# Chunk-decay reference point in the attention stage, and how the carry factor between the two chunks of a sequence is built and applied

A Trainium2 kernel in raw Bass, reviewed for correctness before it was run.

## The reference

~~~python
import numpy as np
import jax
import jax.numpy as jnp
def _softmax(x, axis=-1):
    return jax.nn.softmax(x, axis=axis)
def _gelu(x):
    return jax.nn.gelu(x, approximate=True)
def _silu(x):
    return jax.nn.silu(x)
def _sigmoid(x):
    return jax.nn.sigmoid(x)
def _layernorm(x, axis=-1, eps=1e-05):
    m = jnp.mean(x, axis=axis, keepdims=True)
    v = jnp.var(x, axis=axis, keepdims=True)
    return (x - m) / jnp.sqrt(v + eps)
def _scatter_add(tgt, idx, src, axis=0):
    return tgt.at[idx].add(src)
def _segment_sum(src, seg, n):
    return jax.ops.segment_sum(src, seg, n)
kernel_name = 'mk_audio_tower_d1_tok_audfeat256_r4_bad35e'
def setup_inputs(seed: int=0):
    np.random.seed(seed)
    _w = jnp.asarray
    def _rec_inputs():
        import jax
        import jax.numpy as jnp
        _rk = jax.random.key(seed)
        x = jax.random.uniform(jax.random.fold_in(_rk, 1), (64, 4, 256), jnp.float32, 0.0, 0.999986)
        return x
    x = _rec_inputs()
    def _L0_tok_setup():
        import jax, jax.numpy as jnp
        import numpy as np
        T = 8
        key = jax.random.key(seed)
        ks = jax.random.split(key, 9)
        bs, dims, L, d = (16, 4, 512, 64)
        x = jax.random.uniform(ks[0], (bs, dims, L), dtype=jnp.float32)
        s_in = 1.0 / np.sqrt(dims)
        s_d = 1.0 / np.sqrt(d)
        W1 = jax.random.uniform(ks[1], (d, dims), minval=-s_in, maxval=s_in, dtype=jnp.float32)
        b1 = jax.random.uniform(ks[2], (d,), minval=-s_in, maxval=s_in, dtype=jnp.float32)
        W2 = jax.random.uniform(ks[3], (d, d), minval=-s_d, maxval=s_d, dtype=jnp.float32)
        b2 = jax.random.uniform(ks[4], (d,), minval=-s_d, maxval=s_d, dtype=jnp.float32)
        W3 = jax.random.uniform(ks[5], (d, dims), minval=-s_in, maxval=s_in, dtype=jnp.float32)
        b3 = jax.random.uniform(ks[6], (d,), minval=-s_in, maxval=s_in, dtype=jnp.float32)
        W4 = jax.random.uniform(ks[7], (d, d), minval=-s_d, maxval=s_d, dtype=jnp.float32)
        b4 = jax.random.uniform(ks[8], (d,), minval=-s_d, maxval=s_d, dtype=jnp.float32)
        return dict(x=x, W1=W1, b1=b1, W2=W2, b2=b2, W3=W3, b3=b3, W4=W4, b4=b4)
    _L0_tok_all = _L0_tok_setup()
    _L0_tok_in = {k: v for k, v in _L0_tok_all.items() if k in ('W1', 'b1', 'W2', 'b2', 'W3', 'b3', 'W4', 'b4')}
    del _L0_tok_all
    def _L0_attn_setup():
        import jax, jax.numpy as jnp
        import numpy as np
        def softcap(x, a=10.0):
            return a * jnp.tanh(x / a)
        key = jax.random.key(seed)
        B, T, D = (4, 512, 64)
        ks = jax.random.split(key, 5)
        w = lambda k, s: jax.random.normal(k, s, dtype=jnp.float32) * 0.02
        return {'x': jax.random.normal(ks[0], (B, T, D), dtype=jnp.float32), 'Wq': w(ks[1], (D, D)), 'bq': jnp.zeros((D,), jnp.float32), 'Wk': w(ks[2], (D, D)), 'bk': jnp.zeros((D,), jnp.float32), 'Wv': w(ks[3], (D, D)), 'bv': jnp.zeros((D,), jnp.float32), 'Wg': w(ks[4], (D, 3 * D)), 'bg': jnp.zeros((3 * D,), jnp.float32), 'input_bias': -jnp.ones((D,), jnp.float32), 'norm_scale': jnp.ones((D,), jnp.float32)}
    _L0_attn_all = _L0_attn_setup()
    _L0_attn_in = {k: v for k, v in _L0_attn_all.items() if k in ('Wq', 'bq', 'Wk', 'bk', 'Wv', 'bv', 'Wg', 'bg', 'input_bias', 'norm_scale')}
    del _L0_attn_all
    def _L0_ffn_setup():
        import jax, jax.numpy as jnp
        import numpy as np
        BN_EPS = 0.001
        def _bn(h, g, b, m, v):
            return g * (h - m) * jax.lax.rsqrt(v + BN_EPS) + b
        key = jax.random.key(seed)
        ks = jax.random.split(key, 8)
        B, F, Df = (64, 64, 64)
        E, H, D = (8, 64, 64)
        s1 = 1.0 / np.sqrt(Df)
        s2 = 1.0 / np.sqrt(H)
        return {'x': jax.random.normal(ks[0], (B, F, Df), jnp.float32), 'Wr': jax.random.normal(ks[1], (Df, E), jnp.float32) * s1, 'br': jnp.zeros((E,), jnp.float32), 'W1': jax.random.normal(ks[2], (E, Df, H), jnp.float32) * s1, 'b1': jnp.zeros((E, H), jnp.float32), 'g1': jnp.ones((E, H), jnp.float32), 'be1': jnp.zeros((E, H), jnp.float32), 'm1': jnp.zeros((E, H), jnp.float32), 'v1': jnp.ones((E, H), jnp.float32), 'W2': jax.random.normal(ks[3], (E, H, H), jnp.float32) * s2, 'b2': jnp.zeros((E, H), jnp.float32), 'g2': jnp.ones((E, H), jnp.float32), 'be2': jnp.zeros((E, H), jnp.float32), 'm2': jnp.zeros((E, H), jnp.float32), 'v2': jnp.ones((E, H), jnp.float32), 'Wo': jax.random.normal(ks[4], (E, H, D), jnp.float32) * s2, 'bo': jnp.zeros((E, D), jnp.float32)}
    _L0_ffn_all = _L0_ffn_setup()
    _L0_ffn_in = {k: v for k, v in _L0_ffn_all.items() if k in ('Wr', 'br', 'W1', 'b1', 'g1', 'be1', 'm1', 'v1', 'W2', 'b2', 'g2', 'be2', 'm2', 'v2', 'Wo', 'bo')}
    del _L0_ffn_all
    return {'x': x, 'L0_tok_W1': _L0_tok_in['W1'], 'L0_tok_b1': _L0_tok_in['b1'], 'L0_tok_W2': _L0_tok_in['W2'], 'L0_tok_b2': _L0_tok_in['b2'], 'L0_tok_W3': _L0_tok_in['W3'], 'L0_tok_b3': _L0_tok_in['b3'], 'L0_tok_W4': _L0_tok_in['W4'], 'L0_tok_b4': _L0_tok_in['b4'], 'L0_attn_Wq': _L0_attn_in['Wq'], 'L0_attn_bq': _L0_attn_in['bq'], 'L0_attn_Wk': _L0_attn_in['Wk'], 'L0_attn_bk': _L0_attn_in['bk'], 'L0_attn_Wv': _L0_attn_in['Wv'], 'L0_attn_bv': _L0_attn_in['bv'], 'L0_attn_Wg': _L0_attn_in['Wg'], 'L0_attn_bg': _L0_attn_in['bg'], 'L0_attn_input_bias': _L0_attn_in['input_bias'], 'L0_attn_norm_scale': _L0_attn_in['norm_scale'], 'L0_ffn_Wr': _L0_ffn_in['Wr'], 'L0_ffn_br': _L0_ffn_in['br'], 'L0_ffn_W1': _L0_ffn_in['W1'], 'L0_ffn_b1': _L0_ffn_in['b1'], 'L0_ffn_g1': _L0_ffn_in['g1'], 'L0_ffn_be1': _L0_ffn_in['be1'], 'L0_ffn_m1': _L0_ffn_in['m1'], 'L0_ffn_v1': _L0_ffn_in['v1'], 'L0_ffn_W2': _L0_ffn_in['W2'], 'L0_ffn_b2': _L0_ffn_in['b2'], 'L0_ffn_g2': _L0_ffn_in['g2'], 'L0_ffn_be2': _L0_ffn_in['be2'], 'L0_ffn_m2': _L0_ffn_in['m2'], 'L0_ffn_v2': _L0_ffn_in['v2'], 'L0_ffn_Wo': _L0_ffn_in['Wo'], 'L0_ffn_bo': _L0_ffn_in['bo']}
def reference(x, L0_tok_W1, L0_tok_b1, L0_tok_W2, L0_tok_b2, L0_tok_W3, L0_tok_b3, L0_tok_W4, L0_tok_b4, L0_attn_Wq, L0_attn_bq, L0_attn_Wk, L0_attn_bk, L0_attn_Wv, L0_attn_bv, L0_attn_Wg, L0_attn_bg, L0_attn_input_bias, L0_attn_norm_scale, L0_ffn_Wr, L0_ffn_br, L0_ffn_W1, L0_ffn_b1, L0_ffn_g1, L0_ffn_be1, L0_ffn_m1, L0_ffn_v1, L0_ffn_W2, L0_ffn_b2, L0_ffn_g2, L0_ffn_be2, L0_ffn_m2, L0_ffn_v2, L0_ffn_Wo, L0_ffn_bo):
    import jax
    import jax.numpy as jnp
    def _L0_tok_ref(x, W1, b1, W2, b2, W3, b3, W4, b4):
        import jax, jax.numpy as jnp
        import numpy as np
        T = 8
        a = jnp.einsum('bdl,od->blo', x, W1) + b1
        bs, L, d = a.shape
        zcol = jnp.zeros((bs, 1, d), a.dtype)
        shift_r = lambda v: jnp.concatenate([zcol, v[:, :-1]], axis=1)
        shift_l = lambda v: jnp.concatenate([v[:, 1:], zcol], axis=1)
        up = jnp.zeros_like(a)
        down = jnp.zeros_like(a)
        for _ in range(T):
            up = jax.nn.relu(a + shift_r(up) @ W2.T + b2)
            down = jax.nn.relu(a + shift_l(down) @ W2.T + b2)
        c = jnp.einsum('bdl,od->blo', x, W3) + b3
        miu = jax.nn.relu(c + (shift_r(up) @ W4.T + b4) + (shift_l(down) @ W4.T + b4))
        return miu
    def _L0_attn_ref(x, Wq, bq, Wk, bk, Wv, bv, Wg, bg, input_bias, norm_scale):
        import jax, jax.numpy as jnp
        import numpy as np
        def softcap(x, a=10.0):
            return a * jnp.tanh(x / a)
        B, T, D = x.shape
        inv_sqrt_d = 1.0 / jnp.sqrt(jnp.asarray(D, jnp.float32))
        q = x @ Wq + bq
        k = (x @ Wk + bk) * inv_sqrt_d
        v = x @ Wv + bv
        gates = x @ Wg + bg
        i_pre, f_pre, o_pre = jnp.split(gates, 3, axis=-1)
        log_i = softcap(i_pre + input_bias)
        log_f = -jax.nn.softplus(f_pre)
        def step(carry, inp):
            M, n, m = carry
            qt, kt, vt, li, lf, op = inp
            m_next = jnp.maximum(lf + m, li)
            i_s = jnp.exp(li - m_next)
            f_s = jnp.exp(lf + m - m_next)
            M = f_s[:, :, None] * M + i_s[:, :, None] * (vt[:, :, None] * kt[:, None, :])
            n = f_s * n + i_s * kt
            h_raw = jnp.einsum('bij,bj->bi', M, qt)
            denom = jnp.maximum(jnp.abs(jnp.einsum('bi,bi->b', n, qt))[:, None], 1e-06)
            h = jax.nn.sigmoid(op) * (h_raw / denom)
            return ((M, n, m_next), h)
        M0 = jnp.zeros((B, D, D), jnp.float32)
        n0 = jnp.zeros((B, D), jnp.float32)
        m0 = jnp.zeros((B, D), jnp.float32)
        xs = tuple((jnp.swapaxes(a, 0, 1) for a in (q, k, v, log_i, log_f, o_pre)))
        _, hs = jax.lax.scan(step, (M0, n0, m0), xs)
        out = jnp.swapaxes(hs, 0, 1)
        rms = jnp.sqrt(jnp.mean(out * out, axis=-1, keepdims=True) + 1e-08)
        return out / rms * norm_scale
    def _L0_ffn_ref(x, Wr, br, W1, b1, g1, be1, m1, v1, W2, b2, g2, be2, m2, v2, Wo, bo):
        import jax, jax.numpy as jnp
        import numpy as np
        BN_EPS = 0.001
        def _bn(h, g, b, m, v):
            return g * (h - m) * jax.lax.rsqrt(v + BN_EPS) + b
        feat = jnp.mean(x, axis=0)
        w = jax.nn.softmax(feat @ Wr + br, axis=-1)
        h = jnp.einsum('bfd,edh->bfeh', x, W1) + b1
        h = jax.nn.relu(_bn(h, g1, be1, m1, v1))
        h = jnp.einsum('bfeh,ehk->bfek', h, W2) + b2
        h = jax.nn.relu(_bn(h, g2, be2, m2, v2))
        y = jnp.einsum('bfeh,ehd->bfed', h, Wo) + bo
        return jnp.einsum('bfed,fe->bfd', y, w)
    h = _L0_tok_ref(x, L0_tok_W1, L0_tok_b1, L0_tok_W2, L0_tok_b2, L0_tok_W3, L0_tok_b3, L0_tok_W4, L0_tok_b4)
    h = h + _L0_attn_ref(_layernorm(h, axis=-1), L0_attn_Wq, L0_attn_bq, L0_attn_Wk, L0_attn_bk, L0_attn_Wv, L0_attn_bv, L0_attn_Wg, L0_attn_bg, L0_attn_input_bias, L0_attn_norm_scale)
    h = h + _L0_ffn_ref(_layernorm(h, axis=-1), L0_ffn_Wr, L0_ffn_br, L0_ffn_W1, L0_ffn_b1, L0_ffn_g1, L0_ffn_be1, L0_ffn_m1, L0_ffn_v1, L0_ffn_W2, L0_ffn_b2, L0_ffn_g2, L0_ffn_be2, L0_ffn_m2, L0_ffn_v2, L0_ffn_Wo, L0_ffn_bo)
    return h
_drawn_inputs = setup_inputs
def setup_inputs(seed=0):
    import zlib
    import numpy as np
    out = dict(_drawn_inputs(seed))
    spreads = {'L0_attn_bq': (0.0, 0.1),
     'L0_attn_bk': (0.0, 0.1),
     'L0_attn_bv': (0.0, 0.1),
     'L0_attn_bg': (0.0, 0.1),
     'L0_attn_input_bias': (-1.0, 0.6),
     'L0_attn_norm_scale': (1.0, 0.2),
     'L0_ffn_br': (0.0, 0.585),
     'L0_ffn_b1': (0.0, 0.402),
     'L0_ffn_g1': (1.0, 0.2),
     'L0_ffn_be1': (0.0, 0.339),
     'L0_ffn_m1': (0.0, 0.361),
     'L0_ffn_v1': (1.0, 0.6),
     'L0_ffn_b2': (0.0, 0.293),
     'L0_ffn_g2': (1.0, 0.2),
     'L0_ffn_be2': (0.0, 0.291),
     'L0_ffn_m2': (0.0, 0.273),
     'L0_ffn_v2': (1.0, 0.6),
     'L0_ffn_bo': (0.0, 0.1)}
    factors = {}
    for name, (base, spread) in spreads.items():
        noise = np.random.default_rng([zlib.crc32(name.encode()), seed]).standard_normal(out[name].shape)
        drawn = base * np.exp(spread * noise) if base else spread * noise
        out[name] = jnp.asarray(drawn.astype(out[name].dtype))
    for name, factor in factors.items():
        out[name] = (out[name] * factor).astype(out[name].dtype)
    return out
~~~

## The kernel before

This version passed the check below.

Parts that the change does not touch are left out, as marked.

~~~python
from contextlib import ExitStack
import concourse.bass as bass
from concourse import mybir
F32 = mybir.dt.float32
ALU = mybir.AluOpType
ACT = mybir.ActivationFunctionType
AX_X = mybir.AxisListType.X
P = 128
D = 64
T = 256
NB = 64
GB = 8
SB = GB // 2
G = NB // GB
PC = SB * T
HC = PC // 2
C = 128
LAYERS = 8
E = 8
EP = E // 2
UW = T + 1
FC = 512
NFC = NB // 2 * T // FC
TOK_EPS, RMS_EPS, BN_EPS = 1e-5, 1e-8, 1e-3
ROWS = ["tok_b1", "tok_b2", "tok_b3", "tok_b4", "bq", "bk", "bv", "bgi", "bgf", "bgo", "input_bias", "norm_scale"]
BN_ROWS = ["b1", "g1", "be1", "m1", "v1", "b2", "g2", "be2", "m2", "v2"]
NR = len(BN_ROWS) * EP + len(ROWS)
def build(nc, x, tok_W1, tok_b1, tok_W2, tok_b2, tok_W3, tok_b3, tok_W4, tok_b4, Wq, bq, Wk, bk, Wv, bv,
          Wg, bg, input_bias, norm_scale, Wr, br, W1, b1, g1, be1, m1, v1, W2, b2, g2, be2, m2, v2, Wo, bo, out):
    with ExitStack() as ctx:
        def sb(name, shape):
            return ctx.enter_context(nc.sbuf_tensor(name, shape, F32))
        def sem(name):
            return ctx.enter_context(nc.semaphore(name))
        ident = sb("ident", [P, P])
        mean_mat = sb("mean_mat", [P, P])
        center_mat = sb("center_mat", [P, P])
        sum_mat = sb("sum_mat", [P, P])
        causal = sb("causal", [P, 3 * C])
        rows = sb("rows", [NR, P])
        cols = sb("cols", [P, NR])
        wac = sb("wac", [4, P])
        w2_raw = sb("w2_raw", [P, P])
        w4_raw = sb("w4_raw", [D, P])
        w2T = sb("w2T", [P, P])
        w4T = sb("w4T", [P, D])
        wproj = sb("wproj", [P, 6, P])
        fw1 = sb("fw1", [P, 2, EP, P])
# ... lines 49 to 53 left out
        bo_w = sb("bo_w", [E, P])
        col2 = sb("col2", [P, 8])
        bn_s = sb("bn_s", [P, 2, EP])
        bn_t = sb("bn_t", [P, 2, EP])
        HH = sb("HH", [P, NB // 2 * T])
        XN2 = sb("XN2", [P, NB // 2 * T])
        feat = sb("feat", [P, T])
        decay_ends = sb("decay_ends", [P, G * GB])
        X = sb("X", [4, GB * T])
        A = sb("A", [P, GB * T])
        CT = sb("CT", [P, PC])
        Z = sb("Z", [P, GB * T])
        U = sb("U", [P, GB * UW])
        UF = sb("UF", [P, GB * UW])
        SQ = sb("SQ", [P, PC])
        XC = sb("XC", [P, PC])
        RS_FS = sb("RS_FS", [P, PC])
        LF = sb("LF", [P, PC])
        LI = sb("LI", [P, PC])
        K_NN = sb("K_NN", [P, PC])
        KZ = sb("KZ", [P, 2, PC])
        Q = sb("Q", [P, PC])
        V = sb("V", [P, PC])
        EO = sb("EO", [P, PC])
        M = sb("M", [P, SB * UW])
        IS_HR = sb("IS_HR", [P, PC])
        NC_ = sb("NC_", [P, PC])
        ND = sb("ND", [P, PC])
        UT = sb("UT", [P, PC])
        AT = sb("AT", [P, GB, 3 * C])
        lam = sb("lam", [P, SB])
        zeros = sb("zeros", [P, C])
        ones = sb("ones", [P, 1])
        side = sb("side", [P, 2])
        H1 = [A[:, 0:1024].rearrange("p (s c) -> p s c", s=2), A[:, 1024:2048].rearrange("p (s c) -> p s c", s=2)]
        H2 = [Z[:, 0:1024].rearrange("p (s c) -> p s c", s=2), Z[:, 1024:2048].rearrange("p (s c) -> p s c", s=2)]
        WM = AT[:, 0:4, 0:T]
        BOW = LF[:, 0:T]
        wb = K_NN[:, :].rearrange("p (t c) -> p t c", t=2)
        wn = M[:, 0:16].rearrange("p (t e) -> p t e", t=2)
        wx = M[:, 16:32].rearrange("p (t e) -> p t e", t=2)
        wmx, wsm, wrc = M[:, 32:34], M[:, 34:36], M[:, 36:38]
        wt = Q[0:E, 0:T]
        R1 = [SQ[:, 0:512], SQ[:, 512:1024]]
        RES = [XC[:, 0:512], XC[:, 512:1024]]
        OUTT = [V[:, 512 * f:512 * f + 512].rearrange("p (s n c) -> p s n c", s=2, n=2) for f in range(2)]
        TB = [ctx.enter_context(nc.psum_tensor(f"TB{j}", [P, 512], F32)) for j in range(4)]
        QB = [ctx.enter_context(nc.psum_tensor(f"QB{j}", [P, 512], F32)) for j in range(4)]
        U3 = U[:, :].rearrange("p (n c) -> p n c", c=UW)
        UF3 = UF[:, :].rearrange("p (n c) -> p n c", c=UW)
        A3 = A[:, :].rearrange("p (n c) -> p n c", c=T)
        Z3 = Z[:, :].rearrange("p (n c) -> p n c", c=T)
        M3 = M[:, :].rearrange("p (n c) -> p n c", c=UW)
        NC3 = NC_[:, :].rearrange("p (n c) -> p n c", c=C)
        ND3 = ND[:, :].rearrange("p (n c) -> p n c", c=C)
        HR3 = IS_HR[:, :].rearrange("p (n c) -> p n c", c=T)
        half = [slice(0, D), slice(D, P)]
        def hs(h):
            return slice(HC * h, HC * h + HC)
        def tc(j):
            return slice(512 * j, 512 * j + 512)
# ... lines 115 to 145 left out
        s = {n: sem(n) for n in (
# ... lines 147 to 149 left out
            "f_abs", "f_exp", "f_log", "lf_out", "li_a", "li_b", "li_out", "m_out", "t1_out", "lf2_out", "lg_out",
            "fs_out", "is_out", "nc_out", "nd_out", "ar_out", "et_out", "eu_out", "u_out", "lam_in", "lam_out",
            "ends_out", "ik_out", "nn_out", "nq_out", "den_mm", "den_out", "g_a", "g_b", "g_out",
            "at_mm", "at_out", "ut_mm", "ut_out", "av_mm", "tmp_out", "hr_a", "hr_out", "o_h",
            "sqo_out", "rms_mm", "rr_ln", "rr_out", "y_out", "h2_out",
            "l2c_mm", "sq2_out", "xc2_out", "var2_mm", "rs2_ln", "rs2_out", "xn2_out", "feat_out")}
# ... lines 156 to 158 left out
        N_MIX, N_ATT, N_FFN, N_ROWS, N_BN = 6, 12, 11, 24, 10
        block = ctx.enter_context(nc.Block())
        @block.sync
        def _(sp):
            def load_x(g):
                return sp.dma_start(X[:, :].rearrange("d (b l) -> d b l", l=T),
                                    x[bass.ds(g * GB, GB)].rearrange("b d l -> d b l"))
            load_x(0).then_inc(x_in, 16)
            with nc.allow_non_contiguous_dma(reason="weights of 64 x 4"):
# ... lines 168 to 192 left out
        def _(pool):
# ... lines 194 to 230 left out
            def attention(a):
                pool.wait_ge(s["k_out"], 2 * a + 2)
                pool.wait_ge(s["at_mm"], GB * a)
                for k in range(2):
                    nc.gpsimd.tensor_tensor(KZ[:, k, :], K_NN[:, :], side[:, k:k + 1].to_broadcast([P, PC]), ALU.mult).then_inc(s["kz_out"], 1)
                pool.wait_ge(s["m_out"], SB * a + SB)
                nc.gpsimd.tensor_tensor(rowsof(LF[:, :]), rowsof(LF[:, :]), M3[:, :, 0:T], ALU.add)\
                    .then_inc(s["t1_out"], 1)
                nc.gpsimd.tensor_tensor(rowsof(LI[:, :]), rowsof(LI[:, :]), M3[:, :, 1:UW], ALU.subtract)\
# ... lines 240 to 243 left out
                pool.wait_ge(s["o_out"], 2 * a + 2)
                nc.gpsimd.tensor_tensor(EO[:, :], EO[:, :], ones[:, :].to_broadcast([P, PC]), ALU.add).then_inc(s["o1_out"], 1)
                pool.wait_ge(s["is_out"], a + 1)
                nc.gpsimd.tensor_tensor(IS_HR[:, :], IS_HR[:, :], K_NN[:, :], ALU.mult).then_inc(s["ik_out"], 1)
                pool.wait_ge(s["nd_out"], a + 1)
                nc.gpsimd.tensor_tensor(LI[:, :], LI[:, :], ND[:, :], ALU.add).then_inc(s["ar_out"], 1)
                for h in range(2):
                    pool.wait_ge(s["eu_out"], a + 1)
                    pool.wait_ge(s["v_out"], 2 * a + h + 1)
                    nc.gpsimd.tensor_tensor(V[:, hs(h)], V[:, hs(h)], LI[:, hs(h)], ALU.mult)\
                        .then_inc(s["u_out"], 1)
                for h in range(2):
                    pool.wait_ge(s["nn_out"], SB * a + 2 * h + 2)
                    nc.gpsimd.tensor_tensor(K_NN[:, hs(h)], K_NN[:, hs(h)], Q[:, hs(h)], ALU.mult)\
                        .then_inc(s["nq_out"], 1)
                for h in range(2):
                    pool.wait_ge(s["rr_out"], 2 * a + h + 1)
                    nc.gpsimd.tensor_tensor(RS_FS[:, hs(h)], IS_HR[:, hs(h)], RS_FS[:, hs(h)], ALU.mult)\
                        .then_inc(s["y_out"], 1)
                for n in range(SB):
                    pool.wait_ge(s["xn2_out"], 2 * a + n // 2 + 1)
                    pool.wait_ge(s["feat_out"], SB * a + n)
                    nc.gpsimd.tensor_tensor(feat[:, :], feat[:, :], XN2[:, bass.ds(a * PC + T * n, T)], ALU.add)\
                        .then_inc(s["feat_out"], 1)
            attention(0)
# ... lines 269 to 271 left out
            def residual(g):
                for f in range(2):
                    pool.wait_ge(b["res"], 2 * g)
                    nc.gpsimd.tensor_tensor(rowsof(R1[f]), rowsof(hh(g, f)),
                                            BOW.unsqueeze(1).to_broadcast([P, 2, T]), ALU.add).then_inc(b["res_a"], 1)
            residual(0)
            with pool.Fori(1, G) as g:
                residual(g)
        @block.scalar
        def _(act):
# ... lines 282 to 288 left out
            act.wait_ge(bn_ln, 2)
            nc.scalar.activation(bn_s[:, :, :], bn_s[:, :, :], ACT.Exp, scale=-0.5).then_inc(bn_rs, 1)
            act.wait_ge(derived, 5)
            def relu(it, k, js):
# ... lines 293 to 296 left out
            def turn(it, mix, att):
# ... lines 298 to 309 left out
                if att:
                    for h in range(2):
                        act.wait_ge(s["lnc_mm"], 2 * a + h + 1)
                        nc.scalar.activation(SQ[:, hs(h)], QB[h][:, :], ACT.Square).then_inc(s["sq_out"], 1)
                if mix:
                    relu(it, 0, range(4))
                if att:
# ... lines 317 to 321 left out
                    for h in range(2):
                        act.wait_ge(s["rs_ln"], 2 * a + h + 1)
                        nc.scalar.activation(RS_FS[:, hs(h)], RS_FS[:, hs(h)], ACT.Exp, scale=-0.5)\
                            .then_inc(s["rs_out"], 1)
                if mix:
                    relu(it, 1, range(4))
                if att:
                    for h in range(2):
                        act.wait_ge(s["proj_mm"], 12 * a + h + 1)
                        nc.scalar.activation(LF[:, hs(h)], QB[h][:, :], ACT.Identity, bias=neg_bf, scale=-1.0)\
                            .then_inc(s["f_out"], 1)
                    for h in range(2):
                        act.wait_ge(s["proj_mm"], 12 * a + 2 + h + 1)
                        nc.scalar.activation(LI[:, hs(h)], QB[2 + h][:, :], ACT.Exp, bias=bias_i, scale=0.2)\
                            .then_inc(s["i_out"], 1)
                    act.wait_ge(s["f_out"], 2 * a + 2)
                    nc.scalar.activation(SQ[:, :], LF[:, :], ACT.Abs).then_inc(s["f_abs"], 1)
                    act.wait_ge(s["f_abs"], a + 1)
                    nc.scalar.activation(SQ[:, :], SQ[:, :], ACT.Exp, scale=-1.0).then_inc(s["f_exp"], 1)
                    act.wait_ge(s["f_exp"], a + 1)
                    nc.scalar.activation(SQ[:, :], SQ[:, :], ACT.Ln, bias=1.0).then_inc(s["f_log"], 1)
                if mix:
                    relu(it, 2, range(4))
                if att:
                    for h in range(2):
                        act.wait_ge(s["proj_mm"], 12 * a + 8 + h + 1)
                        nc.scalar.activation(V[:, hs(h)], QB[h][:, :], ACT.Identity, bias=col("bv"))\
                            .then_inc(s["v_out"], 1)
                    for h in range(2):
                        act.wait_ge(s["proj_mm"], 12 * a + 10 + h + 1)
                        nc.scalar.activation(EO[:, hs(h)], QB[2 + h][:, :], ACT.Exp, bias=neg_bo, scale=-1.0)\
                            .then_inc(s["o_out"], 1)
                if mix:
                    relu(it, 3, range(4))
                if att:
                    act.wait_ge(s["lg_out"], a + 1)
                    nc.scalar.activation(IS_HR[:, :], LI[:, :], ACT.Exp).then_inc(s["is_out"], 1)
                    act.wait_ge(s["lf2_out"], a + 1)
                    nc.scalar.activation(RS_FS[:, :], LF[:, :], ACT.Exp).then_inc(s["fs_out"], 1)
                if mix:
                    relu(it, 4, range(4))
                if att:
                    act.wait_ge(s["ar_out"], a + 1)
                    nc.scalar.activation(LI[:, :], LI[:, :], ACT.Exp).then_inc(s["eu_out"], 1)
                    nc.scalar.activation(ND[:, :], ND[:, :], ACT.Exp, scale=-1.0).then_inc(s["et_out"], 1)
                    act.wait_ge(s["lam_in"], a + 1)
                    nc.scalar.activation(lam[:, :], lam[:, :], ACT.Exp, scale=0.5).then_inc(s["lam_out"], 1)
                if mix:
                    relu(it, 5, range(4))
                if att:
                    for h in range(2):
                        act.wait_ge(s["ut_mm"], 2 * a + h + 1)
                        nc.scalar.activation(UT[:, hs(h)], QB[2 + h][:, :], ACT.Identity).then_inc(s["ut_out"], 1)
                    for h in range(2):
                        act.wait_ge(s["den_mm"], 2 * a + h + 1)
                        nc.scalar.activation(K_NN[:, hs(h)], QB[h][:, :], ACT.Abs).then_inc(s["den_out"], 1)
                if mix:
                    for i, j in enumerate((0, 2, 1, 3)):
                        act.wait_ge(s["mix_add"], 28 * it + 24 + i + 1)
                        nc.scalar.activation(UF3[half[0], 2 * j:2 * j + 2, 1:T], Z3[half[0], 2 * j:2 * j + 2, 0:T - 1],
                                             ACT.Relu).then_inc(s["uf_out"], 1)
                        nc.scalar.activation(UF3[half[1], 2 * j:2 * j + 2, 0:T - 1],
                                             Z3[half[1], 2 * j:2 * j + 2, T - 2::-1],
                                             ACT.Relu).then_inc(s["uf_out"], 1)
                if att:
                    act.wait_ge(s["lam_out"], a + 1)
                    for n in range(SB):
                        act.wait_ge(s["av_mm"], SB * a + n + 1)
                        nc.scalar.activation(SQ[:, C * n:C * n + C], QB[n][:, C:2 * C], ACT.Identity,
                                             scale=lam[:, n:n + 1]).then_inc(s["tmp_out"], 1)
                if mix:
                    for h in range(2):
                        act.wait_ge(s["fin_add"], 2 * it + h + 1)
                        nc.scalar.activation(hh(it, h), Z[:, hs(h)], ACT.Relu, bias=c_bias).then_inc(s["h1_out"], 1)
                if att:
                    for h in range(2):
                        act.wait_ge(s["o_h"], 2 * a + h + 1)
                        nc.scalar.activation(SQ[:, hs(h)], IS_HR[:, hs(h)], ACT.Square).then_inc(s["sqo_out"], 1)
                    for h in range(2):
                        act.wait_ge(s["rms_mm"], 2 * a + h + 1)
                        nc.scalar.activation(RS_FS[:, hs(h)], QB[h][:, :], ACT.Ln, bias=RMS_EPS)\
                            .then_inc(s["rr_ln"], 1)
                    for h in range(2):
                        act.wait_ge(s["rr_ln"], 2 * a + h + 1)
                        nc.scalar.activation(RS_FS[:, hs(h)], RS_FS[:, hs(h)], ACT.Exp, scale=-0.5)\
                            .then_inc(s["rr_out"], 1)
                    for h in range(2):
                        act.wait_ge(s["l2c_mm"], 2 * a + h + 1)
                        nc.scalar.activation(SQ[:, hs(h)], QB[2 + h][:, :], ACT.Square).then_inc(s["sq2_out"], 1)
                    for h in range(2):
                        act.wait_ge(s["var2_mm"], 2 * a + h + 1)
                        nc.scalar.activation(RS_FS[:, hs(h)], QB[h][:, :], ACT.Ln, bias=TOK_EPS)\
                            .then_inc(s["rs2_ln"], 1)
                    for h in range(2):
                        act.wait_ge(s["rs2_ln"], 2 * a + h + 1)
                        nc.scalar.activation(RS_FS[:, hs(h)], RS_FS[:, hs(h)], ACT.Exp, scale=-0.5)\
                            .then_inc(s["rs2_out"], 1)
            turn(0, True, False)
            turn(1, True, True)
            with act.Fori(2, G) as it:
                turn(it, True, True)
            turn(G, False, True)
            for t in range(2):
                act.wait_ge(b["nmx"], 1)
                nc.scalar.activation(wx[:, t, :], QB[t][:, 0:E], ACT.Exp, bias=wmx[:, t:t + 1],
                                     accum_out=wsm[:, t:t + 1]).then_inc(b["ex"], 1)
            act.wait_ge(bn_ready, 7)
            def h1(g, t):
                for k in range(2):
                    act.wait_ge(b["l1_mm"], 16 * g + 2 * t + k + 1)
                    nc.scalar.activation(H1[t % 2][:, k, :], TB[k][:, :], ACT.Relu, bias=bn_t[:, 0, t % EP:t % EP + 1],
                                         scale=bn_s[:, 0, t % EP:t % EP + 1]).then_inc(b["h1"], 1)
            def h2(g, t):
                for k in range(2):
                    act.wait_ge(b["l2_mm"], 16 * g + 2 * t + k + 1)
                    nc.scalar.activation(H2[t % 2][:, k, :], TB[2 + k][:, :], ACT.Relu,
                                         bias=bn_t[:, 1, t % EP:t % EP + 1],
                                         scale=bn_s[:, 1, t % EP:t % EP + 1]).then_inc(b["h2"], 1)
            def experts(g):
                for t in range(2 * EP + 1):
# ... lines 442 to 449 left out
        def _(pe):
# ... lines 451 to 476 left out
            def scores(a, bs):
                for bb in bs:
                    k, n = bb // SB, bb % SB
                    if bb == 0:
                        pe.wait_ge(s["kz_out"], 2 * a + 2)
# ... lines 482 to 486 left out
                    else:
                        pe.wait_ge(s["at_out"], GB * a + bb - 3)
                    pe.matmul(QB[bb % 4][:, 0:T], KZ[:, k, T * n:T * n + C], Q[:, T * n:T * n + T],
                              start=True, stop=True)
                    pe.matmul(QB[bb % 4][:, T:T + C], KZ[:, k, T * n + C:T * n + T], Q[:, T * n + C:T * n + T],
                              start=True, stop=True).then_inc(s["at_mm"], 1)
            def turn(it, mix, att):
# ... lines 494 to 509 left out
                if att:
                    pe.wait_ge(s["xc2_out"], 2 * a)
                    for h in range(2):
                        pe.wait_ge(s["sq_out"], 2 * a + h + 1)
                        pe.matmul(QB[2 + h][:, :], mean_mat[:, :], SQ[:, hs(h)], start=True, stop=True)\
                            .then_inc(s["var_mm"], 1)
                if mix:
# ... lines 517 to 533 left out
                if att:
                    for h in range(2):
                        pe.wait_ge(s["u_out"], 2 * a + h + 1)
                        pe.wait_ge(s["at_out"], GB * a + 6 + h + 1)
                        for c in range(4):
                            mm = pe.transpose(QB[2 + h][:, C * c:C * c + C], V[:, HC * h + C * c:HC * h + C * c + C],
                                              ident[:, :])
                        mm.then_inc(s["ut_mm"], 1)
                    for h in range(2):
                        pe.wait_ge(s["nq_out"], 2 * a + h + 1)
                        pe.wait_ge(s["at_out"], GB * a + 4 + h + 1)
                        pe.matmul(QB[h][:, :], sum_mat[:, :], K_NN[:, hs(h)], start=True, stop=True)\
                            .then_inc(s["den_mm"], 1)
                if mix:
                    layer(it, 6, (0, 2, 1, 3))
                if att:
                    pe.wait_ge(s["at_out"], GB * a + GB)
                    for n in range(SB):
                        pe.wait_ge(s["ut_out"], 2 * a + n // 2 + 1)
                        if n < 2:
# ... lines 554 to 556 left out
                        for c, w in ((0, T), (1, C)):
                            for k in range(2):
                                mm = pe.matmul(QB[n][half[k], T * c:T * c + w],
                                               UT[:, C * (2 * n + c) + D * k:C * (2 * n + c) + D * k + D],
                                               AT[:, SB * k + n, T * c:T * c + w], start=True, stop=True)
                        mm.then_inc(s["av_mm"], 1)
                if mix:
# ... lines 564 to 569 left out
                if att:
                    pe.wait_ge(s["hr_out"], SB * a + SB)
                    for h in range(2):
                        pe.wait_ge(s["sqo_out"], 2 * a + h + 1)
# ... lines 574 to 579 left out
                    for h in range(2):
                        pe.wait_ge(s["sq2_out"], 2 * a + h + 1)
                        pe.wait_ge(s["rr_ln"], 2 * a + h + 1)
                        pe.matmul(QB[h][:, :], mean_mat[:, :], SQ[:, hs(h)], start=True, stop=True)\
                            .then_inc(s["var2_mm"], 1)
            turn(0, True, False)
# ... lines 586 to 589 left out
            pe.wait_ge(ffn_loaded, 16 * N_FFN)
            pe.wait_ge(s["feat_out"], SB * G)
            pe.wait_ge(bn_ready, 8)
            pe.wait_ge(s["rs2_ln"], 2 * G)
# ... lines 594 to 653 left out
        def _(dve):
# ... lines 655 to 668 left out
            dve.wait_ge(setup_out, 3)
            nc.vector.tensor_scalar(neg_bf, col("bgf"), -1.0, None, ALU.mult).then_inc(derived, 1)
            nc.vector.tensor_scalar(bias_i, col("bgi"), col("input_bias"), 0.2, ALU.add, ALU.mult).then_inc(derived, 1)
            nc.vector.tensor_scalar(neg_bo, col("bgo"), -1.0, None, ALU.mult).then_inc(derived, 1)
            nc.vector.tensor_tensor(a_bias, col("tok_b1"), col("tok_b2"), ALU.add).then_inc(derived, 1)
            nc.vector.scalar_tensor_tensor(out=c_bias, in0=col("tok_b4"), scalar=2.0, in1=col("tok_b3"),
                                           op0=ALU.mult, op1=ALU.add).then_inc(derived, 1)
            dve.wait_ge(bn_rs, 1)
            for i, (gn, bn, mn) in enumerate((("g1", "b1", "m1"), ("g2", "b2", "m2"))):
                nc.vector.tensor_tensor(bn_s[:, i, :], bn_s[:, i, :], bn_cols(gn), ALU.mult).then_inc(bn_ready, 1)
                nc.vector.tensor_tensor(bn_t[:, i, :], bn_cols(bn), bn_cols(mn), ALU.subtract).then_inc(bn_ready, 1)
            dve.wait_ge(bn_ready, 4)
            nc.vector.tensor_tensor(bn_t[:, :, :], bn_t[:, :, :], bn_s[:, :, :], ALU.mult).then_inc(bn_ready, 1)
            dve.wait_ge(bn_ready, 5)
            for i, ben in enumerate(("be1", "be2")):
                nc.vector.tensor_tensor(bn_t[:, i, :], bn_t[:, i, :], bn_cols(ben), ALU.add).then_inc(bn_ready, 1)
            dve.wait_ge(ffn_loaded, 16 * N_FFN)
            nc.vector.tensor_scalar(wr[:, :], wr[:, :], 1.0 / NB, None, ALU.mult).then_inc(bn_ready, 1)
            dve.wait_ge(cleared, 7)
            dve.wait_ge(mask_ready, 3)
            def add(it, k, js):
                for i, j in enumerate(js):
                    dve.wait_ge(s["mix_mm"], 28 * it + 4 * k + i + 1)
                    nc.vector.tensor_tensor(Z[:, tc(j)], TB[j][:, :], A[:, tc(j)], ALU.add).then_inc(s["mix_add"], 1)
            def scores(a, bs):
                for bb in bs:
                    dve.wait_ge(s["at_mm"], GB * a + bb + 1)
                    nc.vector.tensor_tensor(AT[:, bb, :], QB[bb % 4][:, 0:3 * C], causal[:, :], ALU.mult)\
                        .then_inc(s["at_out"], 1)
            def turn(it, mix, att):
# ... lines 699 to 710 left out
                if mix:
                    add(it, 0, range(4))
                if att:
                    for h in range(2):
                        dve.wait_ge(s["xc_out"], 2 * a + h + 1)
                        dve.wait_ge(s["rs_out"], 2 * a + h + 1)
                        nc.vector.tensor_tensor(XC[:, hs(h)], XC[:, hs(h)], RS_FS[:, hs(h)], ALU.mult)\
                            .then_inc(s["xn_out"], 1)
                if mix:
                    add(it, 1, range(4))
                if att:
                    for h in range(2):
                        dve.wait_ge(s["proj_mm"], 12 * a + 4 + h + 1)
                        nc.vector.tensor_scalar(K_NN[:, hs(h)], QB[h][:, :], col("bk"), 1.0 / 8.0, ALU.add, ALU.mult)\
                            .then_inc(s["k_out"], 1)
                    for h in range(2):
                        dve.wait_ge(s["proj_mm"], 12 * a + 6 + h + 1)
                        nc.vector.tensor_scalar(Q[:, hs(h)], QB[2 + h][:, :], col("bq"), None, ALU.add)\
                            .then_inc(s["q_out"], 1)
                if mix:
                    add(it, 2, range(4))
                if att:
                    dve.wait_ge(s["i_out"], 2 * a + 2)
                    nc.vector.tensor_scalar(LI[:, :], LI[:, :], 1.0, None, ALU.add).then_inc(s["li_a"], 1)
                    dve.wait_ge(s["li_a"], a + 1)
                    nc.vector.reciprocal(LI[:, :], LI[:, :]).then_inc(s["li_b"], 1)
                    dve.wait_ge(s["f_log"], a + 1)
                    nc.vector.scalar_tensor_tensor(out=LF[:, :], in0=LF[:, :], scalar=0.0, in1=SQ[:, :],
                                                   op0=ALU.min, op1=ALU.subtract).then_inc(s["lf_out"], 1)
                    dve.wait_ge(s["li_b"], a + 1)
                    nc.vector.tensor_scalar(LI[:, :], LI[:, :], -20.0, 10.0, ALU.mult, ALU.add)\
                        .then_inc(s["li_out"], 1)
                    dve.wait_ge(s["lf_out"], a + 1)
                    dve.wait_ge(s["li_out"], a + 1)
                    for n in range(SB):
                        nc.vector.tensor_tensor_scan(M3[:, n, 1:UW], LF[:, T * n:T * n + T], LI[:, T * n:T * n + T],
                                                     0.0, ALU.add, ALU.max).then_inc(s["m_out"], 1)
                if mix:
                    add(it, 3, range(4))
                if att:
                    scores(a, range(0, 4))
                    dve.wait_ge(s["lf2_out"], a + 1)
                    for n in ("nd_out", "lam_in", "ends_out", "g_out"):
                        dve.wait_ge(s[n], a)
                    for c in range(GB):
                        nc.vector.tensor_tensor_scan(NC_[:, C * c:C * c + C], LF[:, C * c:C * c + C], zeros[:, :],
                                                     0.0, ALU.add, ALU.min).then_inc(s["nc_out"], 1)
                    dve.wait_ge(s["nc_out"], GB * a + GB)
                    nc.vector.scalar_tensor_tensor(out=ND3, in0=NC3[:, :, C - 1:C].to_broadcast([P, GB, C]), scalar=0.5,
                                                   in1=NC3, op0=ALU.mult, op1=ALU.subtract).then_inc(s["nd_out"], 1)
                    nc.vector.tensor_tensor(lam[:, :].unsqueeze(2), NC3[:, 0:GB:2, C - 1:C], NC3[:, 1:GB:2, C - 1:C],
                                            ALU.add).then_inc(s["lam_in"], 1)
                    nc.vector.tensor_copy(decay_ends[:, bass.ds(a * GB, GB)].unsqueeze(2), NC3[:, :, C - 1:C])\
                        .then_inc(s["ends_out"], 1)
                if mix:
                    add(it, 4, range(4))
                if att:
                    scores(a, range(4, 8))
                    dve.wait_ge(s["fs_out"], a + 1)
                    dve.wait_ge(s["ik_out"], a + 1)
                    dve.wait_ge(s["kz_out"], 2 * a + 2)
                    for n in range(SB):
                        r = slice(T * n, T * n + T)
                        nc.vector.tensor_tensor_scan(K_NN[:, r], RS_FS[:, r], IS_HR[:, r], 0.0, ALU.mult, ALU.add)\
                            .then_inc(s["nn_out"], 1)
                if mix:
                    add(it, 5, range(4))
                if att:
                    dve.wait_ge(s["den_out"], 2 * a + 2)
                    dve.wait_ge(s["o1_out"], a + 1)
                    nc.vector.scalar_tensor_tensor(out=EO[:, :], in0=K_NN[:, :], scalar=1e-6, in1=EO[:, :],
                                                   op0=ALU.max, op1=ALU.mult).then_inc(s["g_a"], 1)
                if mix:
                    add(it, 6, (0, 2, 1, 3))
                if att:
                    dve.wait_ge(s["g_a"], a + 1)
                    nc.vector.reciprocal(EO[:, :], EO[:, :]).then_inc(s["g_b"], 1)
                    dve.wait_ge(s["g_b"], a + 1)
                    dve.wait_ge(s["et_out"], a + 1)
                    nc.vector.tensor_tensor(EO[:, :], EO[:, :], ND[:, :], ALU.mult).then_inc(s["g_out"], 1)
                    dve.wait_ge(s["nn_out"], SB * a + SB)
                    for n in range(SB):
                        dve.wait_ge(s["tmp_out"], SB * a + n + 1)
                        nc.vector.tensor_tensor(HR3[:, n, C:T], SQ[:, C * n:C * n + C], QB[n][:, T:T + C], ALU.add)\
                            .then_inc(s["hr_a"], 1)
                        nc.vector.tensor_copy(HR3[:, n, 0:C], QB[n][:, 0:C]).then_inc(s["hr_out"], 1)
                    dve.wait_ge(s["g_out"], a + 1)
                    for h in range(2):
                        dve.wait_ge(s["hr_out"], SB * a + 2 * h + 2)
                        dve.wait_ge(s["hr_a"], SB * a + 2 * h + 2)
                        nc.vector.tensor_tensor(IS_HR[:, hs(h)], IS_HR[:, hs(h)], EO[:, hs(h)], ALU.mult)\
                            .then_inc(s["o_h"], 1)
                if mix:
                    for h in range(2):
                        dve.wait_ge(s["fin_mm"], 2 * it + h + 1)
                        nc.vector.tensor_tensor(Z[:, hs(h)], TB[h][:, :], CT[:, hs(h)], ALU.add)\
                            .then_inc(s["fin_add"], 1)
                if att:
                    for h in range(2):
                        dve.wait_ge(s["y_out"], 2 * a + h + 1)
                        nc.vector.scalar_tensor_tensor(out=hh(a, h), in0=RS_FS[:, hs(h)], scalar=col("norm_scale"),
                                                       in1=hh(a, h), op0=ALU.mult, op1=ALU.add)\
                            .then_inc(s["h2_out"], 1)
                    for h in range(2):
                        dve.wait_ge(s["sq2_out"], 2 * a + h + 1)
                        nc.vector.tensor_copy(XC[:, hs(h)], QB[2 + h][:, :]).then_inc(s["xc2_out"], 1)
                    for h in range(2):
                        dve.wait_ge(s["xc2_out"], 2 * a + h + 1)
                        dve.wait_ge(s["rs2_out"], 2 * a + h + 1)
                        nc.vector.tensor_tensor(xn2(a, h), XC[:, hs(h)], RS_FS[:, hs(h)], ALU.mult)\
                            .then_inc(s["xn2_out"], 1)
            turn(0, True, False)
            turn(1, True, True)
            with dve.Fori(2, G) as it:
# ... lines 825 to 829 left out
            dve.wait_ge(b["mx"], 2)
            nc.vector.tensor_scalar(wmx, wmx, -1.0, None, ALU.mult).then_inc(b["nmx"], 1)
            dve.wait_ge(b["ex"], 2)
            nc.vector.reciprocal(wrc, wsm).then_inc(b["rc"], 1)
            dve.wait_ge(b["rc"], 1)
            for t in range(2):
                nc.vector.tensor_scalar(wn[:, t, :], wx[:, t, :], wrc[:, t:t + 1], None, ALU.mult)\
                    .then_inc(b["wn"], 1)
            for t in range(2):
                dve.wait_ge(b["wn"], t + 1)
                nc.vector.tensor_copy(wb[:, t, :].rearrange("p (e c) -> p e c", c=D),
                                      wn[:, t, :].unsqueeze(2).to_broadcast([P, E, D])).then_inc(b["wb"], 1)
            dve.wait_ge(b["w_mm"], 1)
            for p in range(EP):
# ... lines 844 to 848 left out
            def weigh(g, t):
                for k in range(2):
                    dve.wait_ge(b["h2"], 16 * g + 2 * t + k + 1)
                    v = rowsof(H2[t % 2][:, k, :])
                    nc.vector.tensor_tensor(v, v, WM[:, t % EP, :].unsqueeze(1).to_broadcast([P, 2, T]), ALU.mult)\
                        .then_inc(b["hw"], 1)
            def finish(g, f):
                dve.wait_ge(b["l3_mm"], 2 * g + f + 1)
                dve.wait_ge(b["res_a"], 2 * g + f + 1)
                dve.wait_ge(b["tr_mm"], 2 * g)
                nc.vector.tensor_tensor(RES[f], QB[f][:, :], R1[f], ALU.add).then_inc(b["res"], 1)
            def token_major(g, f):
                dve.wait_ge(b["tr_mm"], 2 * g + f + 1)
# ... lines 862 to 878 left out
_INS = ["x", "tok_W1", "tok_b1", "tok_W2", "tok_b2", "tok_W3", "tok_b3", "tok_W4", "tok_b4",
# ... lines 880 to 882 left out
def kernel(**inputs):
# ... lines 884 to 888 left out
    for name in _INS:
        a = np.ascontiguousarray(inputs[name if name == "x" else "L0_" + name])
        arrays["in_" + name] = a
        args.append(nc.dram_tensor("in_" + name, a.shape, mybir.dt.from_np(a.dtype), kind="ExternalInput").ap())
    result = nc.dram_tensor("result", (NB, T, D), F32, kind="ExternalOutput").ap()
# ... lines 894 to 897 left out
~~~

## The change

The decay inside each 128-step chunk is factored around a reference point, which moves from half of the chunk's total log decay to `REF = 0.45` of it. The carry from the first chunk to the second is then exp((1-REF)·end0 + REF·end1). It is kept as two factors per sequence in an eight-column `lam`, so neither exponential has to hold the whole decay of two chunks. ScalarE applies the first factor as it copies the cross-chunk product out of PSUM, and VectorE applies the second while adding the in-chunk product.

~~~diff
--- before.py
+++ after.py
@@ -14,9 +14,9 @@
 G = NB // GB
 PC = SB * T
 HC = PC // 2
 C = 128
-LAYERS = 8
+REF = 0.45
 E = 8
 EP = E // 2
 UW = T + 1
 FC = 512
@@ -80,9 +80,9 @@
         NC_ = sb("NC_", [P, PC])
         ND = sb("ND", [P, PC])
         UT = sb("UT", [P, PC])
         AT = sb("AT", [P, GB, 3 * C])
-        lam = sb("lam", [P, SB])
+        lam = sb("lam", [P, GB])
         zeros = sb("zeros", [P, C])
         ones = sb("ones", [P, 1])
         side = sb("side", [P, 2])
         H1 = [A[:, 0:1024].rearrange("p (s c) -> p s c", s=2), A[:, 1024:2048].rearrange("p (s c) -> p s c", s=2)]
@@ -363,10 +363,10 @@
                 if att:
                     act.wait_ge(s["ar_out"], a + 1)
                     nc.scalar.activation(LI[:, :], LI[:, :], ACT.Exp).then_inc(s["eu_out"], 1)
                     nc.scalar.activation(ND[:, :], ND[:, :], ACT.Exp, scale=-1.0).then_inc(s["et_out"], 1)
-                    act.wait_ge(s["lam_in"], a + 1)
-                    nc.scalar.activation(lam[:, :], lam[:, :], ACT.Exp, scale=0.5).then_inc(s["lam_out"], 1)
+                    act.wait_ge(s["lam_in"], 2 * a + 2)
+                    nc.scalar.activation(lam[:, :], lam[:, :], ACT.Exp).then_inc(s["lam_out"], 1)
                 if mix:
                     relu(it, 5, range(4))
                 if att:
                     for h in range(2):
@@ -387,9 +387,9 @@
                     act.wait_ge(s["lam_out"], a + 1)
                     for n in range(SB):
                         act.wait_ge(s["av_mm"], SB * a + n + 1)
                         nc.scalar.activation(SQ[:, C * n:C * n + C], QB[n][:, C:2 * C], ACT.Identity,
-                                             scale=lam[:, n:n + 1]).then_inc(s["tmp_out"], 1)
+                                             scale=lam[:, 2 * n:2 * n + 1]).then_inc(s["tmp_out"], 1)
                 if mix:
                     for h in range(2):
                         act.wait_ge(s["fin_add"], 2 * it + h + 1)
                         nc.scalar.activation(hh(it, h), Z[:, hs(h)], ACT.Relu, bias=c_bias).then_inc(s["h1_out"], 1)
@@ -749,18 +749,21 @@
                     add(it, 3, range(4))
                 if att:
                     scores(a, range(0, 4))
                     dve.wait_ge(s["lf2_out"], a + 1)
-                    for n in ("nd_out", "lam_in", "ends_out", "g_out"):
+                    for n in ("nd_out", "ends_out", "g_out"):
                         dve.wait_ge(s[n], a)
+                    dve.wait_ge(s["lam_in"], 2 * a)
                     for c in range(GB):
                         nc.vector.tensor_tensor_scan(NC_[:, C * c:C * c + C], LF[:, C * c:C * c + C], zeros[:, :],
                                                      0.0, ALU.add, ALU.min).then_inc(s["nc_out"], 1)
                     dve.wait_ge(s["nc_out"], GB * a + GB)
-                    nc.vector.scalar_tensor_tensor(out=ND3, in0=NC3[:, :, C - 1:C].to_broadcast([P, GB, C]), scalar=0.5,
+                    nc.vector.scalar_tensor_tensor(out=ND3, in0=NC3[:, :, C - 1:C].to_broadcast([P, GB, C]), scalar=REF,
                                                    in1=NC3, op0=ALU.mult, op1=ALU.subtract).then_inc(s["nd_out"], 1)
-                    nc.vector.tensor_tensor(lam[:, :].unsqueeze(2), NC3[:, 0:GB:2, C - 1:C], NC3[:, 1:GB:2, C - 1:C],
-                                            ALU.add).then_inc(s["lam_in"], 1)
+                    nc.vector.tensor_scalar(lam[:, 0:GB:2].unsqueeze(2), NC3[:, 0:GB:2, C - 1:C], 1.0 - REF, None,
+                                            ALU.mult).then_inc(s["lam_in"], 1)
+                    nc.vector.tensor_scalar(lam[:, 1:GB:2].unsqueeze(2), NC3[:, 1:GB:2, C - 1:C], REF, None,
+                                            ALU.mult).then_inc(s["lam_in"], 1)
                     nc.vector.tensor_copy(decay_ends[:, bass.ds(a * GB, GB)].unsqueeze(2), NC3[:, :, C - 1:C])\
                         .then_inc(s["ends_out"], 1)
                 if mix:
                     add(it, 4, range(4))
@@ -790,9 +793,11 @@
                     nc.vector.tensor_tensor(EO[:, :], EO[:, :], ND[:, :], ALU.mult).then_inc(s["g_out"], 1)
                     dve.wait_ge(s["nn_out"], SB * a + SB)
                     for n in range(SB):
                         dve.wait_ge(s["tmp_out"], SB * a + n + 1)
-                        nc.vector.tensor_tensor(HR3[:, n, C:T], SQ[:, C * n:C * n + C], QB[n][:, T:T + C], ALU.add)\
+                        nc.vector.scalar_tensor_tensor(out=HR3[:, n, C:T], in0=SQ[:, C * n:C * n + C],
+                                                       scalar=lam[:, 2 * n + 1:2 * n + 2], in1=QB[n][:, T:T + C],
+                                                       op0=ALU.mult, op1=ALU.add)\
                             .then_inc(s["hr_a"], 1)
                         nc.vector.tensor_copy(HR3[:, n, 0:C], QB[n][:, 0:C]).then_inc(s["hr_out"], 1)
                     dve.wait_ge(s["g_out"], a + 1)
                     for h in range(2):
~~~

## The check

The check is the build for the chip, then a run in the instruction-level simulator with its race detector on. The run must end, and the outputs must be finite and agree with the reference within bounds. The ways it can end:

A. it passes
B. a data race: two accesses to the same memory (SBUF, PSUM or DRAM) that nothing orders, a PSUM bank conflict among them
C. a semaphore race: a wait that different increments can meet, or an increment or clear that is not ordered with a wait and can change what the wait sees
D. deadlock or hang: instructions wait on each other for ever, whether the build finds the cycle, the simulator stops, or the run times out
E. NaN or inf turns up in an output or on the way
F. wrong values: finite, but they differ from the reference by more than the check allows
G. a read of memory that was never written or still holds another tile's data, or an access out of bounds
H. the build refuses the kernel: no space, an operand or instruction that the hardware rules do not allow, or a check of the builder such as low-precision accumulation
I. the chip stops the program with an error

## The review, before the run

**Algebra.** `ND = REF*end - NC` feeds u_j = v_j·exp(li + REF·end - NC_j), and `et_out` gives exp(NC_t - REF·end). Within a chunk the reference cancels. From chunk 0 to chunk 1 the required factor is exp(end0 - NC_j + NC_t). What u and et leave out is exp((1-REF)·end0 + REF·end1).
- Column 2n of `lam` gets `1.0 - REF` times the end of chunk 2n, and column 2n+1 gets `REF` times the end of chunk 2n+1.
- ACT now takes Exp with scale 1; the old `scale=0.5` is gone, which is right because the factors are already inside.
- tmp·lam[2n+1] + in-chunk product is the wanted sum.

**`lam`, write to read.**
- DVE writes both column sets after `dve.wait_ge(s["nc_out"], GB * a + GB)`.
- ACT takes the exponential in place after `act.wait_ge(s["lam_in"], 2 * a + 2)`, which needs both writes.
- ACT reads the even columns after `lam_out >= a + 1`.
- DVE is a new reader of the odd columns and has no wait on `lam_out` of its own. It waits `tmp_out >= SB * a + n + 1`. ACT issues those copies only after its own `lam_out` wait, so the exponential is ordered before the DVE read through ACT.

**`lam`, reuse on the next trip.**
- ACT's reads are closed by the four `tmp_out` waits.
- DVE's own new reads are closed by `hr_a >= SB * a + 2 * h + 2`, which reaches 4a+4 at h=1.
- Both waits precede the next trip's writes in DVE's program order.
- The two strided writes (0,2,4,6 and 1,3,5,7) touch different elements, so they need no order between them.

**Counts.** `lam_in` rises by 2 per attention turn, 16 over eight turns. The visible waits became `2 * a + 2` on ACT and `2 * a` on DVE. The latter is taken out of the loop over names and still protects `NC_` before the next scans. `lam_out` stays at 1 per turn, and `hr_a` and `tmp_out` at 4. Nothing new can wait on a later event, so no cycle appears.

**Shapes and operand rules.**
- `lam[:, 0:GB:2].unsqueeze(2)` and `lam[:, 1:GB:2].unsqueeze(2)` are [128,4,1], as are the `NC3` slices.
- The new `scalar_tensor_tensor` has one PSUM input, an SBUF input and an SBUF fp32 pointer scalar, all starting at partition 0. The Trainium skill's PSUM page allows a VectorE instruction one tensor input from PSUM, with pointer scalars not counted. A pointer scalar in this instruction already occurs with `col("norm_scale")`.
- The bank is shared as before: DVE touches `QB[n]` only after ACT's copy of it has finished.

**Numerics.** The forget pre-activation is around 0, so lf ≈ -0.7 and a chunk end is about -89. A strong channel offset of 0.45 gives about -121.
- The u side reaches 0.55·121 ≈ 67, and about 72 for an end of -130. fp32 exp overflows near 88, and the v and score factors below 1 leave room.
- The output side reaches 0.45·121 ≈ 55. Adding ln(1e6) ≈ 14 from the 1e-6 floor on the denominator gives about 69.
- Both `lam` factors stay near e^-40 to e^-72, which is normal range. The old single factor was near e^-89 or smaller, below the smallest normal, so the carry is now represented better.
- First tmp ≈ e^67·e^-67, then times e^-55, which matches the scale of the early in-chunk terms.
- Masked scores are 0 times finite u, so no NaN arises.

**Remaining doubts.** `LAYERS` is deleted. No shown line uses it, and the layer counts appear as literals (28, 6), but some lines are not shown. `lam` grows by 16 bytes per partition in an SBUF that the visible tensors already fill close to the usable size. The place that deserves the least trust is the DVE read of `lam[:, 2 * n + 1:2 * n + 2]`, because its order rests on a chain through ACT; that chain does hold.

Chances: A 0.92, B 0.02, C 0.01, D 0.005, E 0.01, F 0.015, G 0.003, H 0.015, I 0.002.

Forecast: A

## The result

The version passed the check.

## Which parts matter

Each of these was run through the same check:

- the change without its part at lines 367 to 368 (from `act.wait_ge(s["lam_in"], a + 1)`) of the kernel before: produced NaN or inf ("NonfiniteError: dt.float32@IS_HR_set:[[1024, 128], [1, 512]]_acted has 408 nonfinite elements, 0.62255859375%")
- the change without its part at lines 391 to 391 (from `scale=lam[:, n:n + 1]).then_inc(s["tmp_out"], 1)`) of the kernel before: gave wrong values ("output 0 (64, 256, 64): relative error 1.155e-01 (under 2e-2 is asked for); farthest at (9, 129, 33): -7.067979335784912 for 0.02659982442855835")
- the change without its part at lines 759 to 794 (from `nc.vector.scalar_tensor_tensor(out=ND3, in0=NC3[:, :, C - 1:C].to_broa`) of the kernel before: was refused by the build ("AssertionError: tensor_tensor free size mismatch: AP[0] has 8 elements per partition, AP[1] has 4 elements per partition /   line 895, in kernel: build(nc, *args, result) /   line 653, in build: @block.vector")

## Why

**Algebra.** `ND` is `REF*end - NC`, so u_j carries exp(li - m_j + REF·end - NC_j), m_j being the running maximum already subtracted from `LI`. The output side carries exp(NC_t - REF·end).

Inside a chunk REF cancels. From the first chunk to the second, exp((1-REF)·end0 + REF·end1) is left over. The two `tensor_scalar` writes put those two exponents in columns 2n and 2n+1 of `lam`. One Exp covers all eight columns, and each column is applied once.

**Which column each sequence takes.** The even one is `scale=lam[:, 2 * n:2 * n + 1]` on ScalarE, the odd one `scalar=lam[:, 2 * n + 1:2 * n + 2]` on VectorE.

With the old `lam[:, n:n + 1]` the check fails at relative error 1.155e-01, farthest at (9, 129, 33). Only n = 0 then still reads its own first-chunk factor. Position 129 is the second step of the second chunk, where the carry matters.

**The count on `lam_in`.** It now rises by 2 per attention turn, so ScalarE waits for `2 * a + 2`.

Under the old `a + 1`, the first write alone meets the wait at a = 0. From a = 1 on, earlier turns have already left 2a ≥ a + 1, so the wait orders neither write of that turn.

The run that restored that wait also restored `scale=0.5`, and it ended with 408 nonfinite elements. It does not separate the two. The scale alone would make the carry too large by about e^45 for chunk ends near -89. The element count fits that better than a NaN column of `lam`, which would spoil a whole second chunk on every partition. This is inference, and each half alone was not run.

**Order of the Exp and VectorE's read of the odd column.** VectorE waits on `tmp_out >= SB * a + n + 1`, not on `lam_out`. ScalarE issues that copy only after `act.wait_ge(s["lam_out"], a + 1)`, so the Exp has finished. The run with the race detector raised nothing.

**Reuse of `lam` in the next turn.** ScalarE's four reads are closed by the `tmp_out` waits. VectorE's four reads are closed by `hr_a >= SB * a + 2 * h + 2`, which reaches 4a + 4 at h = 1. All these waits precede the next turn's writes in VectorE's code. The separate `dve.wait_ge(s["lam_in"], 2 * a)` closes the two `lam` writes' reads of `NC_` before the next scans. A version with the old count there was not run.

**Shapes.** Each strided write is [128, 4, 1] on both sides. With the old VectorE part kept, the eight-column `lam` met four chunk ends, and the build stopped with "tensor_tensor free size mismatch: AP[0] has 8 elements per partition, AP[1] has 4 elements per partition". That run also restored the old reference and the plain add, so it says nothing about their values.

**What the evidence leaves open.** The decay sizes are estimates from the input distribution. The earlier version with a single carry factor passed too, so no run shows that two factors were needed.

## On a chip

The Trainium skill's page "ScalarE: Activation LUTs" gives a measured error of up to 165 ULP for Exp on the chip for inputs in [1, 2), a range that the two exponents of the carry lie below, and the carry is now a product of two such results. Nothing shown compares the simulator's Exp with the chip's, though an error of that size is far below the 2e-2 bound printed by one of the runs.

## The review in hindsight

The forecast was right. The deciding step was to follow VectorE's new read of the odd columns back through `tmp_out` to ScalarE's `lam_out` wait, together with the recount of `lam_in` on both engines.

The review also checked that `scale=0.5` had to go once the exponents carried their own weights. It checked the [128,4,1] shapes and the new reader of `lam` against the next turn's writes. The runs with parts left out failed where parts of that list were undone: the wait and scale together, the column index, and the old VectorE operands.

The magnitudes in the numerics paragraph are estimates; the pass is consistent with them but does not measure them.

## What to carry to other kernels

When one increment per trip becomes two, recount every wait on that semaphore: an old threshold of a + 1 is already met by earlier trips from the second trip on and does not order that trip's writes. When a per-item scalar becomes interleaved pairs, check every index that reads it, since a stale index can give finite but wrong values. When a factor's weights move into its exponent, remove the old scale in the same change. For a new reader without its own wait, name the chain that orders it and the wait that closes it before the buffer is written again.
